# Small one-input reductions added between the Vector engine's one-hot batches of the first three node-tile pairs

A Trainium2 kernel in raw Bass, reviewed for correctness before it was run.

## The reference

~~~python
import numpy as np
import jax
import jax.numpy as jnp
def _softmax(x, axis=-1):
    return jax.nn.softmax(x, axis=axis)
def _gelu(x):
    return jax.nn.gelu(x, approximate=True)
def _silu(x):
    return jax.nn.silu(x)
def _sigmoid(x):
    return jax.nn.sigmoid(x)
def _layernorm(x, axis=-1, eps=1e-05):
    m = jnp.mean(x, axis=axis, keepdims=True)
    v = jnp.var(x, axis=axis, keepdims=True)
    return (x - m) / jnp.sqrt(v + eps)
def _scatter_add(tgt, idx, src, axis=0):
    return tgt.at[idx].add(src)
def _segment_sum(src, seg, n):
    return jax.ops.segment_sum(src, seg, n)
kernel_name = 'mk_gnn_preln_d1_gnn_r8_1a4c0d'
def setup_inputs(seed: int=0):
    np.random.seed(seed)
    _w = jnp.asarray
    def _rec_inputs():
        import jax
        import jax.numpy as jnp
        _gk = jax.random.key(seed)
        x = -0.0005121 + 1.001 * jax.random.normal(jax.random.fold_in(_gk, 1), (6250, 64), jnp.float32)
        _s = jax.random.randint(jax.random.fold_in(_gk, 2), (100000,), 0, 6250, jnp.int32)
        _d = jax.random.randint(jax.random.fold_in(_gk, 3), (100000,), 0, 6250, jnp.int32)
        _loop = jnp.arange(6250, dtype=jnp.int32)
        src = jnp.concatenate([_s, _d, _loop])
        dst = jnp.concatenate([_d, _s, _loop])
        _o = jnp.argsort(dst, stable=True)
        src = src[_o]
        dst = dst[_o]
        edge_attr_64 = -8.16379e-05 + 0.999858 * jax.random.normal(jax.random.fold_in(_gk, 12), (206250, 64), jnp.float32)
        return (x, src, dst, edge_attr_64)
    x, src, dst, edge_attr_64 = _rec_inputs()
    def _L0_gnn_setup():
        import jax, jax.numpy as jnp
        import numpy as np
        N_NODES = 6250
        N_EDGES = 200000
        HID = 64
        key = jax.random.key(seed)
        ks = jax.random.split(key, 8)
        node_feat = jax.random.normal(ks[0], (N_NODES, HID), dtype=jnp.float32)
        edge_feat = jax.random.normal(ks[1], (N_EDGES, HID), dtype=jnp.float32)
        src = jax.random.randint(ks[2], (N_EDGES,), 0, N_NODES, dtype=jnp.int32)
        dst = jax.random.randint(ks[3], (N_EDGES,), 0, N_NODES, dtype=jnp.int32)
        s1 = 1.0 / np.sqrt(HID)
        s2 = 1.0 / np.sqrt(2 * HID)
        W1 = jax.random.uniform(ks[4], (HID, 2 * HID), jnp.float32, -s1, s1)
        b1 = jax.random.uniform(ks[5], (2 * HID,), jnp.float32, -s1, s1)
        W2 = jax.random.uniform(ks[6], (2 * HID, HID), jnp.float32, -s2, s2)
        b2 = jax.random.uniform(ks[7], (HID,), jnp.float32, -s2, s2)
        return {'node_feat': node_feat, 'edge_feat': edge_feat, 'src': src, 'dst': dst, 'W1': W1, 'b1': b1, 'W2': W2, 'b2': b2}
    _L0_gnn_all = _L0_gnn_setup()
    _L0_gnn_in = {k: v for k, v in _L0_gnn_all.items() if k in ('W1', 'b1', 'W2', 'b2')}
    del _L0_gnn_all
    return {'x': x, 'src': src, 'dst': dst, 'edge_attr_64': edge_attr_64, 'L0_gnn_W1': _L0_gnn_in['W1'], 'L0_gnn_b1': _L0_gnn_in['b1'], 'L0_gnn_W2': _L0_gnn_in['W2'], 'L0_gnn_b2': _L0_gnn_in['b2']}
def reference(x, src, dst, edge_attr_64, L0_gnn_W1, L0_gnn_b1, L0_gnn_W2, L0_gnn_b2):
    import jax
    import jax.numpy as jnp
    def _L0_gnn_ref(node_feat, edge_feat, src, dst, W1, b1, W2, b2):
        import jax, jax.numpy as jnp
        import numpy as np
        N_NODES = 6250
        N_EDGES = 200000
        HID = 64
        msg = node_feat[src] + edge_feat
        agg = jax.ops.segment_sum(msg, dst, num_segments=node_feat.shape[0])
        h = jax.nn.relu(agg @ W1 + b1)
        return h @ W2 + b2
    h = jnp.maximum(_layernorm(x, axis=-1), 0.0)
    x = x + _L0_gnn_ref(h, edge_attr_64, src, dst, L0_gnn_W1, L0_gnn_b1, L0_gnn_W2, L0_gnn_b2)
    return x
_drawn_inputs = setup_inputs
def setup_inputs(seed=0):
    import zlib
    import numpy as np
    out = dict(_drawn_inputs(seed))
    spreads = {}
    factors = {'L0_gnn_b1': 7.07, 'L0_gnn_b2': 3.761}
    for name, (base, spread) in spreads.items():
        noise = np.random.default_rng([zlib.crc32(name.encode()), seed]).standard_normal(out[name].shape)
        drawn = base * np.exp(spread * noise) if base else spread * noise
        out[name] = jnp.asarray(drawn.astype(out[name].dtype))
    for name, factor in factors.items():
        out[name] = (out[name] * factor).astype(out[name].dtype)
    return out
~~~

## The kernel before

This version passed the check below.

Parts that the change does not touch are left out, as marked.

~~~python
import numpy as np
import concourse.bass as bass
from concourse import mybir
from contextlib import ExitStack
def build_gnn_layer(nc, x, src, dst, edge, w1, b1, w2, b2, out):
    f32, i32, bf16 = mybir.dt.float32, mybir.dt.int32, mybir.dt.bfloat16
    ALU = mybir.AluOpType
    ACT = mybir.ActivationFunctionType
    AX = mybir.AxisListType
    P = 128
    N, F = x.shape
    E = dst.shape[0]
    HID = w1.shape[1]
    EPS = 1e-5
    NT = -(-N // P)
    NLAST = N - (NT - 1) * P
    SLOTS = 64
    LAST = NT // 2
    DTS = LAST + 1
    HALF = 56
    assert NT % 2 == 1 and 2 * HALF >= NLAST and HALF % 8 == 0
    ROWP, STEP = 125, 66
    PER = E // ROWP
    PR = PER // STEP
    ROWS = ROWP * PR
    assert ROWS * STEP == E
    ROWS_16, LAST_16 = 112, 96
    CK, KK, W = 18, 2, 24
    CHUNK = P * KK
    RANGE = CK * CHUNK
    SLOT_EDGES = 4
    PIECE = 3
    PIECES = CK // PIECE
    TILES_E = CK * KK
    BATCH = 26
    ROUNDS, STEPS = 5, 15
    HI = 50
    FAR_NODE = -1.0
    LO_SHIFT, LO_BIT, HI_BITS = 9, 0x80, 0x40000000
    LO_STEP = 1 << LO_SHIFT
    BATCHES = [[26, 26, 26, 25, 25], [19, 19, 18]]
    assert sum(BATCHES[0]) == P and sum(BATCHES[1]) == HALF and max(BATCHES[0]) == BATCH
    def batches_of(j):
        return len(BATCHES[j // LAST])
    def batch_pairs(j, b):
        return BATCHES[j // LAST][b]
    def batch_first(j, b):
        return sum(BATCHES[j // LAST][:b])
    def batch_index(j, b):
        return ROUNDS * j + b
    def steps_of(j):
        return 3 * batches_of(j)
# ... lines 53 to 58 left out
    def counted_after(n):
        j = min(n // ROUNDS, LAST)
        return step_index(j, 3 * (n - ROUNDS * j) + 2) + 1
    def tiles_in(j):
        return 2 if j < LAST else 1
# ... lines 64 to 68 left out
    h_dram = nc.dram_tensor("h_rows", (P * NT, F), f32, kind="Internal").ap()
    comb_dram = nc.dram_tensor("comb_rows", (E + SLOTS, 2), i32, kind="Internal").ap()
    ctx = ExitStack()
    with ctx:
        def sb(name, shape, dt=f32):
            return ctx.enter_context(nc.sbuf_tensor(name, shape, dt))
        def ps(name, shape, dt=f32):
            return ctx.enter_context(nc.psum_tensor(name, shape, dt))
        def sem(name):
            return ctx.enter_context(nc.semaphore(name))
        x_sb = sb("x_sb", [P, NT, F])
        h_sb = sb("h_sb", [P, NT, F])
        h_parts = sb("h_parts", [P, NT, 3, F], bf16)
        counts = [sb(f"counts{b}", [P, NT, 2 * P], bf16) for b in range(2)]
        arena = [counts[b][:, :, :].rearrange("p s q -> p (s q)") for b in range(2)]
        edges = [sb(f"edges{b}", [P, CK, KK * F]) for b in range(SLOT_EDGES)]
        e_hot = [sb(f"e_hot{b}", [P, TILES_E, W]) for b in range(2)]
        lo_hot = [sb(f"lo_hot{b}", [P, BATCH, P], bf16) for b in range(2)]
        hi_hot = [sb(f"hi_hot{b}", [P, BATCH, HI], bf16) for b in range(2)]
        dst_sb = sb("dst_sb", [ROWP, PER + 1], i32)
        comb_sb = arena[0][0:ROWP, 0:4 * PER]
        src_sb = lo_hot[1][:, :, :].rearrange("p i w -> p (i w)")[0:ROWP, 0:2 * PER].bitcast(i32)
        a_eq = arena[0][0:ROWP, 4 * PER:4 * PER + PR * HI]
        assert 4 * PER + PR * HI <= NT * 2 * P and 2 * PER <= BATCH * P
        sq_sb = arena[1][:, 0:2 * NT * F].bitcast(f32).rearrange("p (t f) -> p t f", f=F)
        l_hot = arena[1][0:ROWP, 2 * NT * F:2 * NT * F + PR * P]
        a_lt = arena[1][0:ROWP, 2 * NT * F + PR * P:2 * NT * F + PR * (P + HI)]
        assert 2 * NT * F + PR * (P + HI) <= NT * 2 * P
        agg = arena[0].bitcast(f32)
        comb_words = comb_sb.bitcast(i32).rearrange("p (e q) -> p e q", q=2)[:, :, 0]
        lo_words = e_hot[0][:, :, :].rearrange("p i w -> p (i w)")[:, 0:P].bitcast(i32)
        comb_nodes = comb_sb.bitcast(f32).rearrange("p (e q) -> p e q", q=2)[:, :, 1]
        rest_sb = sq_sb
        def tops(ap):
            return ap[:, :, :].rearrange("p t f -> p (t f)").bitcast(bf16).rearrange("p (t f q) -> p t f q", t=NT, q=2)[:, :, :, 1]
        out_of_order = h_sb[0:ROWP, :, :].rearrange("p t f -> p (t f)")[:, 0:PER]
        first_a = sb("first_a", [ROWP, PR], i32)
        first_b = sb("first_b", [ROWP, PR], i32)
        first_af = sb("first_af", [ROWP, PR, 2], bf16)
        first_bf = sb("first_bf", [ROWP, PR, 2], bf16)
        row_i = sb("row_i", [P, NT], i32)
        row_base = sb("row_base", [P, NT])
        rp_f = sb("rp_f", [P, NT + 1])
        cnt = [sb(f"cnt{b}", [P, 2]) for b in range(2)]
        node_f = sb("node_f", [P, NT + 1])
        g2 = [sb(f"g2_{b}", [P, 2, STEP], i32) for b in range(2)]
        below = [sb(f"below{b}", [P, 2, STEP], bf16) for b in range(2)]
        ell_idx = [sb(f"ell_idx{b}", [P, 2], i32) for b in range(2)]
        ell = [sb(f"ell{b}", [P, 2, SLOTS, 2], i32) for b in range(2)]
        hi_m = [sb(f"hi_m{b}", [P, 2 * SLOTS], bf16) for b in range(2)]
        codes = [sb(f"codes{b}", [P, 2, P, 2], bf16) for b in range(2)]
        r0_f = sb("r0_f", [1, NT])
        r0_i = sb("r0_i", [1, NT], i32)
        dst_rows = [sb(f"dst_rows{b}", [2 * CK, CHUNK], i32) for b in range(2)]
        rel_rows = [sb(f"rel_rows{b}", [2 * CK, CHUNK]) for b in range(2)]
        tile_base = sb("tile_base", [2 * CK, 1])
        rel_sb = [sb(f"rel_sb{b}", [P, 2, CK, KK]) for b in range(2)]
        pad_sb = sb("pad_sb", [SLOTS, 2])
        low_row = sb("low_row", [P, 2, CK])
        win_tab = sb("win_tab", [P, 2, CK, W])
        iota_lo = sb("iota_lo", [P, P], bf16)
        iota_hi = sb("iota_hi", [P, HI], bf16)
        lo_table = sb("lo_table", [P, P], bf16)
        hi_table = sb("hi_table", [P, HI], bf16)
        iota_w = sb("iota_w", [P, W])
        iota_p = sb("iota_p", [P, 1])
        low_raw = sb("low_raw", [P, 20])
        ones = sb("ones", [P, 2 * P])
        ones_b = sb("ones_b", [P, P], bf16)
        wide = sb("wide", [P, 2 * P])
        ident = wide[:, P - 1:2 * P - 1]
        next_a, next_b = wide[:, P:2 * P], wide[:, 0:P]
        ident_b = sb("ident_b", [P, P], bf16)
        mean = sb("mean", [P, NT])
        var = sb("var", [P, NT])
        std = sb("std", [P, NT])
        rstd = sb("rstd", [P, NT])
        eps_col = sb("eps_col", [P, 1])
        w1_sb = sb("w1_sb", [2 * F, HID])
        w2_sb = sb("w2_sb", [HID, F])
        b1_col = sb("b1_col", [HID, 1])
        b2_all = sb("b2_all", [P, F])
        agg_sb = sb("agg_sb", [P, 2 * P])
        hid_sb = sb("hid_sb", [P, 2 * P])
        o_sb = [sb(f"o_sb{b}", [P, 2, F]) for b in range(2)]
        far_w = sb("far_w", [P, 6])
        far_t = sb("far_t", [P, 6])
        far_d = sb("far_d", [P, 3, NT])
        far_c = sb("far_c", [P, 2, 2, CK])
        worst = sb("worst", [P, 1])
        flag_f = sb("flag_f", [1, 1])
        flag_i = sb("flag_i", [1, 1], i32)
        g_dst = sb("g_dst", [P, 1], i32)
        g_src = sb("g_src", [P, 1], i32)
        g_rel = sb("g_rel", [P, 1])
        g_far = sb("g_far", [P, 1])
        g_hot = e_hot[0][:, :, :].rearrange("p i w -> p (i w)")[:, 0:P]
        g_msg = e_hot[1][:, :, :].rearrange("p i w -> p (i w)")[:, 0:2 * F].rearrange("p (m f) -> p m f", m=2)
        count_ps = [ps(f"count_ps{b}", [P, 2, 512]) for b in range(3)]
        sum_ps = [ps(f"sum_ps{b}", [P, 512]) for b in range(2)]
        def hid_ps(f):
            return sum_ps[f % 2][:, 0:2 * P]
        def out_ps(f):
            return sum_ps[f % 2][:, 2 * P:2 * P + 2 * F]
        def codes_ps(j):
            return sum_ps[(j + 1) % 2][:, 3 * P:4 * P].bitcast(bf16)
        def rel_ps(j):
            return sum_ps[j % 2][:, 0:KK * 2 * CK]
        row_ps = sum_ps[0][:, 0:NT]
        shift_ps = sum_ps[LAST % 2][:, 260:261]
        next_ps = sum_ps[LAST % 2][:, 264:264 + NT]
        base_ps = sum_ps[LAST % 2][:, 320:320 + NT]
        worst_ps = sum_ps[(LAST + 1) % 2][:, 3 * P:4 * P]
        SLICES = 4
        CUTS = [NT * s // SLICES for s in range(SLICES + 1)]
        ACT_SLICES = 2
        dst_in, next_in, w_in = sem("dst_in"), sem("next_in"), sem("w_in")
        src_in = sem("src_in")
        x_zero = sem("x_zero")
        x_in = [sem(f"x_in{s}") for s in range(SLICES)]
        const_made, pool_step, dve_step = sem("const_made"), sem("pool_step"), sem("dve_step")
        comb_made, comb_out = sem("comb_made"), sem("comb_out")
        first_made, rows_found, rows_made_idx = sem("first_made"), sem("rows_found"), sem("rows_made_idx")
        mean_made, centered, mean_sub, squared, var_made, std_made = (
            sem("mean_made"), sem("centered"), sem("mean_sub"), sem("squared"), sem("var_made"), sem("std_made"))
        h_made, h_out, part_made, rest_made = sem("h_made"), sem("h_out"), sem("part_made"), sem("rest_made")
        rest_in_parts = sem("rest_in_parts")
        bias_added = sem("bias_added")
        rows_in = [sem("rows_in0"), sem("rows_in1")]
        below_made, cnt_made, rp_made = sem("below_made"), sem("cnt_made"), sem("rp_made")
        shifted, shift_made = sem("shifted"), sem("shift_made")
        idx_made, r0_set, r0_made = sem("idx_made"), sem("r0_set"), sem("r0_made")
        ell_in = [sem("ell_in0"), sem("ell_in1")]
        matched, turned, codes_made = sem("matched"), sem("turned"), sem("codes_made")
        hots_made, counted, copied = sem("hots_made"), sem("counted"), sem("copied")
        dst_rows_in = [sem("dst_rows_in0"), sem("dst_rows_in1")]
        rel_made, rel_turned, rel_copied, e_hots = sem("rel_made"), sem("rel_turned"), sem("rel_copied"), sem("e_hots")
        edges_in = [sem(f"edges_in{b}") for b in range(SLOT_EDGES)]
        edges_done, sums_done = sem("edges_done"), sem("sums_done")
        agg_copied, hid_made, relu_made = sem("agg_copied"), sem("hid_made"), sem("relu_made")
        rows_made, rows_added = sem("rows_made"), sem("rows_added")
        rows_out = [sem("rows_out0"), sem("rows_out1")]
        far_found, far_read, worst_made, worst_turned, flag_made = (
            sem("far_found"), sem("far_read"), sem("worst_made"), sem("worst_turned"), sem("flag_made"))
        def bc(ap, shape):
            return ap.to_broadcast(shape)
        with nc.Block() as block:
# ... lines 216 to 302 left out
            def _(act):
# ... lines 304 to 329 left out
                def take_codes(j):
                    act.wait_ge(turned, j + 1)
                    if j >= 2:
                        act.wait_ge(hots_made, batch_index(j - 1, 0))
                    nc.scalar.copy(codes[j % 2][:, :, :, :],
                                   bc(codes_ps(j).rearrange("p (c i o) -> p c i o", c=2, o=1), [P, 2, P, 2])
# ... lines 336 to 370 left out
                for j in range(DTS + 1):
# ... lines 372 to 379 left out
                    for u in range(steps_of(j) if j < DTS else 0):
                        copy_counts(j, u)
                        if u == 2 and f >= 0:
                            relu(f)
                        if j == 0 and u == 2:
                            take_part(1)
                        if u == 8:
                            take_rel(j)
                        if u == 8 and j + 1 < DTS:
                            take_codes(j + 1)
                relu(DTS - 2)
# ... lines 391 to 393 left out
            def _(pool):
# ... lines 395 to 414 left out
                table(iota_p[:, :], [[0, 1]], 0, 1)
                table(iota_w[:, :], [[1, W]], 0)
                table(low_raw[:, :], [[31, 5], [8, 4]], -8)
                chain(table(node_f[:, :], [[P, NT + 1]], 0, 1))
# ... lines 419 to 423 left out
                def edge_tables():
                    last_shift = float(NLAST - (31 * 4 + 16))
                    nc.gpsimd.tensor_scalar(tile_base[:, :], iota_p[0:2 * CK, :], float(CK), None, ALU.is_ge)
                    nc.gpsimd.tensor_scalar(low_row[:, 0, :], low_raw[:, 0:CK], 0.0, float(P - W), ALU.max, ALU.min)
                    chain(nc.gpsimd.tensor_scalar(low_row[:, 1, :], low_raw[:, 0:CK], last_shift, 0.0, ALU.add, ALU.max))
                    nc.gpsimd.tensor_scalar(tile_base[:, :], tile_base[:, :], float(P), None, ALU.mult)
                    chain(nc.gpsimd.tensor_scalar(low_row[:, 1, :], low_row[:, 1, :], float(P - W), None, ALU.min))
                    for v in range(2):
                        last = nc.gpsimd.tensor_tensor(
                            win_tab[:, v, :, :],
                            bc(iota_w[:, :].rearrange("p (o w) -> p o w", o=1), [P, CK, W]),
                            bc(low_row[:, v, :].rearrange("p (c o) -> p c o", o=1), [P, CK, W]), ALU.add)
                    chain(last)
# ... lines 437 to 452 left out
                def gather_slots(j):
# ... lines 454 to 458 left out
                    for h in range(2):
                        rows = HALF if j == LAST and h == 1 else P
                        nc.gpsimd.indirect_dma_start(
                            out=ell[j % 2][0:rows, h, :, :].rearrange("p s w -> p (s w)"), out_offset=None,
# ... lines 463 to 503 left out
            def _(dve):
# ... lines 505 to 512 left out
                def sum_features(s):
                    at = slice(CUTS[s], CUTS[s + 1])
                    dve.wait_ge(x_in[s], 16 * x_slice_dmas(s))
                    chain(nc.vector.tensor_reduce(mean[:, at], x_sb[:, at, :], AX.X, ALU.add))
                def negative_mean(s):
                    at = slice(CUTS[s], CUTS[s + 1])
# ... lines 519 to 525 left out
                def variance(s):
                    at = slice(CUTS[s], CUTS[s + 1])
                    dve.wait_ge(squared, s + 1)
                    nc.vector.tensor_reduce(var[:, at], sq_sb[:, at, :], AX.X, ALU.add).then_inc(var_made, 1)
                def reciprocal_root():
                    dve.wait_ge(std_made, 1)
                    chain(nc.vector.reciprocal(rstd[:, :], std[:, :]))
                def normalize(first, last):
                    for s in range(first, last):
                        part = h_sb[:, CUTS[s]:CUTS[s + 1], :]
                        nc.vector.scalar_tensor_tensor(out=part, in0=part, scalar=0.0, in1=per_node(rstd, s),
                                                       op0=ALU.max, op1=ALU.mult).then_inc(h_made, 1)
                def find_rows():
                    dve.wait_ge(dst_in, 32)
# ... lines 540 to 548 left out
                        return nc.vector.tensor_tensor(
                            out_ap.rearrange("p (k w t) -> p k w t", w=width // 2, t=2),
                            bc(table_ap.rearrange("p (o w t) -> p o w t", o=1, t=2), [ROWP, PR, width // 2, 2]),
                            bc(values[:, :, :].rearrange("p k (o t) -> p k o t", o=1), [ROWP, PR, width // 2, 2]), op)
                    against(l_hot, iota_lo[0:ROWP, :], first_bf, P, ALU.is_gt)
                    against(a_eq, iota_lo[0:ROWP, 0:HI], first_af, HI, ALU.is_equal)
                    against(a_lt, iota_lo[0:ROWP, 0:HI], first_af, HI, ALU.is_gt).then_inc(first_made, 1)
                def pack_src():
                    dve.wait_ge(src_in, 32)
                    nc.vector.tensor_scalar(comb_words, src_sb, LO_SHIFT, HI_BITS + LO_BIT, ALU.logical_shift_left,
                                            ALU.bitwise_or).then_inc(comb_made, 1)
                def take_rows():
                    dve.wait_ge(rows_found, 1)
                    chain(nc.vector.tensor_scalar(row_base[:, :], row_ps, -1.0, 0.0, ALU.add, ALU.max))
                    nc.vector.tensor_copy(row_i[:, :], row_base[:, :]).then_inc(rows_made_idx, 1)
                    dve.wait_ge(rows_made_idx, 1)
                    chain(nc.vector.tensor_scalar(row_base[:, :], row_base[:, :], float(STEP), None, ALU.mult))
                def find_below(j):
                    n = tiles_in(j)
                    dve.wait_ge(rows_in[j % 2], 32 * (j // 2) + 16 * n)
                    nodes = node_f[:, 2 * j:2 * j + n].rearrange("p (h o) -> p h o", o=1)
                    nc.vector.tensor_tensor(below[j % 2][:, 0:n, :], g2[j % 2][:, 0:n, :],
                                            bc(nodes, [P, n, STEP]), ALU.is_lt).then_inc(below_made, 1)
                def count_below(j):
                    n = tiles_in(j)
                    find_below(j)
                    dve.wait_ge(below_made, j + 1)
                    nc.vector.tensor_reduce(cnt[j % 2][:, 0:n], below[j % 2][:, 0:n, :], AX.X, ALU.add).then_inc(cnt_made, 1)
                def rest_of_h():
                    dve.wait_ge(h_made, SLICES)
                    nc.vector.tensor_tensor(rest_sb, h_sb[:, :, :], tops(h_sb), ALU.subtract).then_inc(rest_made, 1)
                def rest_of_rest():
                    dve.wait_ge(rest_made, 1)
                    nc.vector.tensor_tensor(h_parts[:, :, 2, :], rest_sb, tops(rest_sb), ALU.subtract
                                            ).then_inc(rest_in_parts, 1)
                def set_pointers(j):
                    n = tiles_in(j)
                    dve.wait_ge(cnt_made, j + 1)
                    nc.vector.tensor_tensor(ell_idx[j % 2][:, 0:n], cnt[j % 2][:, 0:n], row_base[:, 2 * j:2 * j + n],
                                            ALU.add).then_inc(idx_made, 1)
                    nc.vector.tensor_tensor(rp_f[:, 2 * j:2 * j + n], cnt[j % 2][:, 0:n], row_base[:, 2 * j:2 * j + n],
                                            ALU.add).then_inc(rp_made, 1)
                def match(j):
                    dve.wait_ge(ell_in[j % 2], 32 * (j // 2 + 1))
                    if j >= 2:
                        dve.wait_ge(turned, j - 1)
                    words = ell[j % 2][:, :, :, :].rearrange("p h s w -> p (h s w)")
                    nodes, his = words.bitcast(f32)[:, 1::2], words.bitcast(bf16)[:, 1::4]
                    for h in range(2):
                        at = slice(h * SLOTS, (h + 1) * SLOTS)
                        col = 2 * j + h
                        last = nc.vector.scalar_tensor_tensor(out=hi_m[j % 2][:, at], in0=nodes[:, at],
                                                              scalar=node_f[:, col:col + 1], in1=his[:, at],
                                                              op0=ALU.not_equal, op1=ALU.add)
                    last.then_inc(matched, 1)
                def hots(j, b):
                    n = batch_index(j, b)
                    pairs = batch_pairs(j, b)
                    first = batch_first(j, b)
                    dve.wait_ge(codes_made, j + 1)
                    if n >= 2:
                        dve.wait_ge(counted, counted_after(n - 2))
                    def one(out_ap, table_ap, which, width):
                        return nc.vector.tensor_tensor(
                            out_ap.rearrange("p i (a t) -> p i a t", t=2),
                            bc(table_ap.rearrange("p (o a t) -> p o a t", o=1, t=2), [P, pairs, width // 2, 2]),
                            bc(codes[j % 2][:, which, first:first + pairs, :].rearrange("p i (o t) -> p i o t", o=1),
                               [P, pairs, width // 2, 2]), ALU.is_equal)
                    one(lo_hot[n % 2][:, 0:pairs, :], lo_table[:, :], 0, P)
                    one(hi_hot[n % 2][:, 0:pairs, :], hi_table[:, :], 1, HI).then_inc(hots_made, 1)
                def edge_hots(m, h):
                    dve.wait_ge(rel_copied, m + 1)
                    t = 2 * m + h
                    if m >= 1:
                        dve.wait_ge(edges_done, t - 1)
                    nc.vector.tensor_tensor(
                        e_hot[h][:, :, :].rearrange("p (c k) w -> p c k w", k=KK),
                        bc(win_tab[:, m // LAST, :, :].rearrange("p c (o w) -> p c o w", o=1), [P, CK, KK, W]),
                        bc(rel_sb[m % 2][:, h, :, :].rearrange("p c (k o) -> p c k o", o=1), [P, CK, KK, W]),
                        ALU.is_equal).then_inc(e_hots, 1)
                def add_rows(f):
                    n = tiles_in(f)
                    dve.wait_ge(rows_made, f + 1)
                    dve.wait_ge(bias_added, f + 1)
                    if f >= 2:
                        dve.wait_ge(rows_out[f % 2], 16 * (f // 2))
                    nc.vector.tensor_tensor(o_sb[f % 2][:, 0:n, :],
                                            out_ps(f)[:, 0:n * F].rearrange("p (h f) -> p h f", f=F),
                                            x_sb[:, 2 * f:2 * f + n, :], ALU.add).then_inc(rows_added, 1)
                def limits():
                    nc.vector.memset(far_t[:, 0:1], float(SLOTS))
                    nc.vector.memset(far_t[:, 5:6], 0.0)
                    for v in range(2):
                        nc.vector.tensor_scalar(far_c[:, v, 0, :], low_row[:, v, :], float(W - 1), iota_p[:, 0:1],
                                                ALU.add, ALU.is_lt)
                        last = nc.vector.tensor_scalar(far_c[:, v, 1, :], low_row[:, v, :], iota_p[:, 0:1], None, ALU.is_le)
                    chain(last)
                    chain(nc.vector.tensor_reduce(far_t[:, 1:5], far_c[:, :, :, :], AX.X, ALU.add))
                    nc.vector.tensor_scalar(far_t[:, 1:5:2], far_t[:, 1:5:2], -float(CHUNK), None, ALU.mult)
                    chain(nc.vector.tensor_scalar(far_t[:, 2:5:2], far_t[:, 2:5:2], float(CHUNK), None, ALU.mult))
                def how_far():
                    dve.wait_ge(far_found, 1)
                    nc.vector.tensor_tensor(far_d[:, 0, :], next_ps, rp_f[:, 0:NT], ALU.subtract)
                    chain(nc.vector.tensor_tensor(far_d[:, 1, :], base_ps, rp_f[:, 0:NT], ALU.subtract))
                    dve.sem_inc(far_read, 1)
                    dve.wait_ge(h_out, 16)
                    dve.wait_ge(next_in, 32)
                    nc.vector.memset(far_w[:, :], 0.0)
                    chain(nc.vector.tensor_tensor(out_of_order, dst_sb[:, 0:PER], dst_sb[:, 1:PER + 1], ALU.is_gt))
                    nc.vector.tensor_reduce(far_w[0:ROWP, 5:6], out_of_order, AX.X, ALU.max)
                    chain(nc.vector.tensor_tensor(far_d[:, 2, :], far_d[:, 0, :], far_d[:, 1, :], ALU.subtract))
                    nc.vector.tensor_reduce(far_w[:, 0:1], far_d[:, 0, :], AX.X, ALU.max)
                    nc.vector.tensor_reduce(far_w[:, 1:3], far_d[:, 1:3, 0:NT - 1], AX.X, ALU.max)
                    chain(nc.vector.tensor_copy(far_w[:, 3:5], far_d[:, 1:3, NT - 1]))
                    chain(nc.vector.tensor_tensor(far_w[:, :], far_w[:, :], far_t[:, :], ALU.subtract))
                    nc.vector.tensor_reduce(worst[:, :], far_w[:, :], AX.X, ALU.max).then_inc(worst_made, 1)
                def make_flag():
                    dve.wait_ge(worst_turned, 1)
                    chain(nc.vector.tensor_reduce(flag_f[:, :], worst_ps[0:1, :], AX.X, ALU.max))
                    chain(nc.vector.tensor_scalar(flag_f[:, :], flag_f[:, :], 0.0, 1.0, ALU.max, ALU.min))
                    nc.vector.tensor_copy(flag_i[:, :], flag_f[:, :]).then_inc(flag_made, 1)
                nc.vector.memset(x_sb[:, NT - 1, :], 0.0).then_inc(x_zero, 1)
                nc.vector.memset(eps_col[:, :], EPS)
                find_rows()
                pack_src()
                sum_features(0)
                take_rows()
                negative_mean(0).then_inc(mean_made, 1)
                sum_features(1)
                negative_mean(1).then_inc(mean_made, 1)
                for s in range(ACT_SLICES, SLICES):
                    subtract_mean(s)
                variance(0)
                count_below(0)
                set_pointers(0)
                for s in range(1, SLICES):
                    variance(s)
                count_below(1)
                set_pointers(1)
                reciprocal_root()
                normalize(0, ACT_SLICES)
                match(0)
                normalize(ACT_SLICES, SLICES)
                dve.wait_ge(const_made, 3)
                for j in range(DTS):
                    for b in range(batches_of(j)):
                        hots(j, b)
                        if j == 0 and b == 0:
                            rest_of_h()
                        if j == 0 and b == 2:
                            rest_of_rest()
                        if b == 0 and j >= 1:
                            edge_hots(j - 1, 0)
                        if b == 1 and j >= 1:
                            edge_hots(j - 1, 1)
                        if b == 2 and j + 1 < DTS:
                            match(j + 1)
                        if b == min(3, batches_of(j) - 1) and j >= 2:
                            add_rows(j - 2)
                        if b == 4 and j == LAST - 2:
                            dve.wait_ge(shifted, 1)
                            nc.vector.tensor_copy(ell_idx[LAST % 2][0:HALF, 1:2], shift_ps[0:HALF, :]).then_inc(shift_made, 1)
                        if b == (1 if j + 2 < LAST else 0) and j + 2 < DTS:
                            count_below(j + 2)
                        if b == (2 if j + 2 < LAST else 1) and j + 2 < DTS:
                            set_pointers(j + 2)
                edge_hots(DTS - 1, 0)
                limits()
                how_far()
                add_rows(DTS - 2)
                make_flag()
                add_rows(DTS - 1)
            @block.tensor
            def _(pe):
                pe.wait_ge(first_made, 1)
                for k in range(PR):
                    nc.tensor.matmul(row_ps, l_hot[:, k * P:(k + 1) * P], a_eq[:, k * HI:k * HI + NT],
                                     start=(k == 0), stop=False, skip_group_check=True)
                for k in range(PR):
                    last = nc.tensor.matmul(row_ps, ones_b[0:ROWP, :], a_lt[:, k * HI:k * HI + NT],
                                            start=False, stop=(k == PR - 1), skip_group_check=True)
                last.then_inc(rows_found, 1)
                pe.wait_ge(const_made, 2)
                def turn_codes(j):
                    pe.wait_ge(matched, j + 1)
                    if j >= 1:
                        pe.wait_ge(codes_made, j)
                    if j >= 3:
                        pe.wait_ge(rows_added, j - 2)
                    los = ell[j % 2][:, :, :, :].rearrange("p h s w -> p (h s w)").bitcast(bf16)[:, 0::4]
                    nc.tensor.transpose(codes_ps(j)[:, 0:P], los, ident_b[:, :])
                    nc.tensor.transpose(codes_ps(j)[:, P:2 * P], hi_m[j % 2][:, :], ident_b[:, :]).then_inc(turned, 1)
                def turn_rel(j):
                    n = tiles_in(j) * CK
                    pe.wait_ge(rel_made, j + 1)
                    if j >= 1:
                        pe.wait_ge(rel_copied, j)
                    if j >= 2:
                        pe.wait_ge(rows_added, j - 1)
                    for k in range(KK):
                        last = nc.tensor.transpose(rel_ps(j)[:, k * 2 * CK:k * 2 * CK + n],
                                                   rel_rows[j % 2][0:n, k:CHUNK:KK], ident[0:n, 0:n])
                    last.then_inc(rel_turned, 1)
                def count(j, u):
                    g = step_index(j, u)
                    n = batch_index(j, u // 3)
                    if u % 3 == 0:
                        pe.wait_ge(hots_made, n + 1)
                    if g >= 3:
                        pe.wait_ge(copied, g - 2)
                    a, b = step_pairs(j, u)
                    for i in range(b - a):
                        for h in range(2):
                            rows = slice(h * SLOTS, (h + 1) * SLOTS)
                            last = nc.tensor.matmul(count_ps[u % 3][:, h, i * NT:(i + 1) * NT],
                                                    lo_hot[n % 2][rows, a + i, :], hi_hot[n % 2][rows, a + i, 0:NT],
                                                    start=True, stop=True)
                    last.then_inc(counted, 1)
# ... lines 767 to 797 left out
                raw = [31 * (c // 4) + 8 * (c % 4) - 8 for c in range(CK)]
                lows = [[min(max(r, 0), P - W) for r in raw],
                        [min(max(r + NLAST - (31 * 4 + 16), 0), P - W) for r in raw]]
                def hidden(f):
                    cols = 2 * P if f < LAST else 2 * HALF
# ... lines 803 to 814 left out
                HIGH = [0, 20, 20, 40, 40, 49]
                LOW = [0, 0, 5, 5, 17, 49]
                assert HIGH[-1] == NT and LOW[-1] == NT
                turn_codes(0)
                for j in range(DTS + 1):
                    m, f = j - 1, j - 2
                    for v in range(ROUNDS):
                        for u in range(3 * v, 3 * v + 3):
                            if j < DTS and u < steps_of(j):
                                count(j, u)
                        if f >= 0 and v == 0:
                            if f == 0:
                                pe.wait_ge(w_in, 80)
                            hidden(f)
                        if f >= 0 and v == 1:
                            rows(f)
                        if m >= 0:
# ... lines 832 to 844 left out
                            high_sums(m, range(HIGH[v], HIGH[v + 1]))
                            if v % 2 == 1 and v // 2 < tiles_in(m):
                                edge_sums(m, v // 2, range(TILES_E))
                            if LOW[v] < LOW[v + 1]:
                                last = low_sums(m, range(LOW[v], LOW[v + 1]))
                            if v == ROUNDS - 1:
                                last.then_inc(sums_done, 1)
                        if v == 2 and j + 1 < DTS:
                            turn_codes(j + 1)
                        if v == 2 and j < DTS:
                            turn_rel(j)
                        if j == LAST - 2 and v == 3:
                            pe.wait_ge(rp_made, DTS)
                            pe.wait_ge(codes_made, LAST)
                            pe.wait_ge(rel_copied, LAST - 1)
                            nc.tensor.matmul(shift_ps[0:P - HALF, :], ident[:, HALF:P], rp_f[:, NT - 1:NT],
                                             start=True, stop=True).then_inc(shifted, 1)
                        if j == LAST and v == 3:
                            pe.wait_ge(r0_set, LAST)
                            pe.wait_ge(rel_copied, DTS)
                            nc.tensor.matmul(next_ps, next_a, rp_f[:, 0:NT], start=True, stop=False)
                            nc.tensor.matmul(next_ps, next_b, rp_f[:, 1:NT + 1], start=False, stop=True)
                            nc.tensor.matmul(base_ps, ones[0:1, 0:P], r0_f[0:1, :], start=True, stop=True
                                             ).then_inc(far_found, 1)
                        if j == DTS and v == 2:
                            pe.wait_ge(worst_made, 1)
                            pe.wait_ge(rows_added, DTS - 1)
# ... lines 872 to 880 left out
        G_TILES = E // P
        G_TWICE = (G_TILES + 1) * P - E
# ... lines 883 to 999 left out
def kernel(**inputs):
# ... lines 1001 to 1005 left out
    for name in names:
        a = np.ascontiguousarray(inputs[name])
        arrays[f"in_{name}"] = a
        args.append(nc.dram_tensor(f"in_{name}", a.shape, mybir.dt.from_np(a.dtype), kind="ExternalInput").ap())
    args.append(nc.dram_tensor("out_0", inputs["x"].shape, mybir.dt.float32, kind="ExternalOutput").ap())
# ... lines 1011 to 1013 left out
~~~

## The change

In the first three node-tile pairs, the Vector engine runs long back-to-back `tensor_tensor` compares with two SBUF inputs, while the Pool engine is still preparing gathers. The change adds `one_input(n)`, a short `tensor_reduce` of `iota_w` into its own column of a new scratch tensor `unread`, after three chosen batches in each of those pairs. It has a single SBUF input and gives Pool work a point between the two-input compares at which to take the shared SBUF port. Nothing reads the result, so the arithmetic of the layer stays as it was.

~~~diff
--- before.py
+++ after.py
@@ -138,8 +138,9 @@
         wide = sb("wide", [P, 2 * P])
         ident = wide[:, P - 1:2 * P - 1]
         next_a, next_b = wide[:, P:2 * P], wide[:, 0:P]
         ident_b = sb("ident_b", [P, P], bf16)
+        unread = sb("unread", [P, 3 * ROUNDS])
         mean = sb("mean", [P, NT])
         var = sb("var", [P, NT])
         std = sb("std", [P, NT])
         rstd = sb("rstd", [P, NT])
@@ -615,8 +616,10 @@
                             bc(codes[j % 2][:, which, first:first + pairs, :].rearrange("p i (o t) -> p i o t", o=1),
                                [P, pairs, width // 2, 2]), ALU.is_equal)
                     one(lo_hot[n % 2][:, 0:pairs, :], lo_table[:, :], 0, P)
                     one(hi_hot[n % 2][:, 0:pairs, :], hi_table[:, :], 1, HI).then_inc(hots_made, 1)
+                def one_input(n):
+                    nc.vector.tensor_reduce(unread[:, n:n + 1], iota_w[:, :], AX.X, ALU.max)
                 def edge_hots(m, h):
                     dve.wait_ge(rel_copied, m + 1)
                     t = 2 * m + h
                     if m >= 1:
@@ -692,8 +695,10 @@
                 dve.wait_ge(const_made, 3)
                 for j in range(DTS):
                     for b in range(batches_of(j)):
                         hots(j, b)
+                        if j < 3 and b in ((1, 3, 4), (0, 2, 3), (0, 2, 3))[j]:
+                            one_input(batch_index(j, b))
                         if j == 0 and b == 0:
                             rest_of_h()
                         if j == 0 and b == 2:
                             rest_of_rest()
~~~

## The check

The check is the build for the chip, then a run in the instruction-level simulator with its race detector on. The run must end, and the outputs must be finite and agree with the reference within bounds. The ways it can end:

A. it passes
B. a data race: two accesses to the same memory (SBUF, PSUM or DRAM) that nothing orders, a PSUM bank conflict among them
C. a semaphore race: a wait that different increments can meet, or an increment or clear that is not ordered with a wait and can change what the wait sees
D. deadlock or hang: instructions wait on each other for ever, whether the build finds the cycle, the simulator stops, or the run times out
E. NaN or inf turns up in an output or on the way
F. wrong values: finite, but they differ from the reference by more than the check allows
G. a read of memory that was never written or still holds another tile's data, or an access out of bounds
H. the build refuses the kernel: no space, an operand or instruction that the hardware rules do not allow, or a check of the builder such as low-precision accumulation
I. the chip stops the program with an error

## The review, before the run

**Source `iota_w`, the place that deserves the least trust.** Pool writes it with `table(iota_w[:, :], [[1, W]], 0)`, which has no increment visible here. Two lines later comes `chain(table(node_f[:, :], ...))`, and Pool's own reader in `edge_tables` relies on that chain to cover `iota_w`.

Vector had no direct read of `iota_w` in the code shown, so its ordering has to be traced afresh. The helper runs after `dve.wait_ge(const_made, 3)`, but the lines that raise `const_made` are hidden, so that wait alone is not proof.

A second path exists. `count_below(0)` and `count_below(1)` run earlier on Vector and wait on `rows_in`. Those increments come from row gathers that take the pointers `row_i`, and the gather helpers are defined after the `node_f` chain in Pool's stream. Pool therefore waits for `node_f` before issuing them.

`find_below` already reads `node_f` under this ordering. `iota_w` precedes `node_f` on the same queue, so its write is covered too. All 128 partitions and all 24 columns are written, so no NaN is read. No later write to `iota_w` is visible.

**Destination `unread`.** Its shape is `[P, 3 * ROUNDS]`, 15 columns. The index is `batch_index(j, b) = 5*j + b`. The calls use 1, 3, 4, then 5, 7, 8, then 10, 12, 13. The maximum is 13, each column is written once, and nothing reads them. There is no RAW, WAR or WAW pair. The tensor has its own allocation and is not a view of `arena`, `e_hot` or `lo_hot`.

**Trip condition.** `j < 3` short-circuits before the three-tuple is indexed. For those trips `batches_of(j)` is 5, so every listed `b` occurs.

**Semaphores.** `one_input` has neither a wait nor an increment. The counts of `dve_step`, `hots_made`, `edges_done`, `matched` and the rest are unchanged. `hots` still puts `hots_made` on the `hi_hot` compare itself, so PE's `pe.wait_ge(hots_made, n + 1)` means the same. No wait can be met by a different increment, and no new cycle is possible.

**Same-engine ordering.** According to the Trainium skill's VectorE page, the pipeline drain does not make a read-after-write safe. The new instruction consumes nothing Vector produced and produces nothing Vector consumes. Existing pairs keep their waits: `find_below` to the reduce goes through `below_made`, and `rest_of_h` to `rest_of_rest` through `rest_made`.

**PSUM.** The helper touches no bank. It only delays Vector slightly. The Vector reads of `sum_ps` in `add_rows` are bracketed by `rows_made` and `rows_added`. PE's reuse waits on `rows_added` in `turn_codes` and `turn_rel`. These are ordered by semaphore, not by timing.

**Shape and dtype.** The operands are fp32 `[128, 24]` to `[128, 1]` with `AX.X` and `ALU.max`. This is the same form as the existing `tensor_reduce(worst[:, :], far_w[:, :], AX.X, ALU.max)`. Both operands start at partition 0, so no quadrant rule applies. A max reduction raises no low-precision accumulation concern.

**Space.** The tensors listed total about 188,400 bytes per partition: arenas 50,176, edges 36,864, `h_parts` 18,816, `x_sb` and `h_sb` 25,088, `lo_hot` 13,312, and the remainder smaller. Another 60 bytes leaves a wide margin below roughly 208 KiB usable. Later tensors shift by 60 bytes or its padded size, which keeps fp32 alignment.

**Port sharing.** The skill's SBUF page says a two-SBUF-input Vector instruction contends with Pool reads, while `tensor_reduce` on trn2 never does. The addition changes timing only.

**Numerics.** No value on the path to `out` depends on `unread`.

The residual risk is a hidden ordering of Pool's tables.

Chances: A 95%, B 2%, C 0.5%, D 0.5%, E 0.3%, F 0.4%, G 0.6%, H 0.6%, I 0.1%.

Forecast: A

## The result

The version passed the check. It also gave the right result on a Trainium2 chip.

## An earlier try

An earlier version of this change failed with a data race:

~~~text
RaceCondition: Single-core race (core 0)
WRITE(spare) without proper synchronization with prior op WRITE(spare) which is DVE instruction #45, but this WRITE is only synchronized with DVE instructions through #42.
Prior Instruction I-4593 : DVE TensorReduce out=[dt.float32@spare_set:[[1, 128], [1, 1]]] in=[dt.float32@iota_w_set:[[24, 128], [1, 24]]] op=AluOpType.max axis=AxisListType.X 
Current Instruction I-4599 : DVE TensorReduce out=[dt.float32@spare_set:[[1, 128], [1, 1]]] in=[dt.float32@iota_w_set:[[24, 128], [1, 24]]] op=AluOpType.max axis=AxisListType.X 
~~~

From that version to this one:

~~~diff
--- before.py
+++ after.py
@@ -133,19 +133,19 @@
         iota_w = sb("iota_w", [P, W])
         iota_p = sb("iota_p", [P, 1])
         low_raw = sb("low_raw", [P, 20])
         ones = sb("ones", [P, 2 * P])
         ones_b = sb("ones_b", [P, P], bf16)
         wide = sb("wide", [P, 2 * P])
         ident = wide[:, P - 1:2 * P - 1]
         next_a, next_b = wide[:, P:2 * P], wide[:, 0:P]
         ident_b = sb("ident_b", [P, P], bf16)
-        spare = sb("spare", [P, 1])
+        unread = sb("unread", [P, 3 * ROUNDS])
         mean = sb("mean", [P, NT])
         var = sb("var", [P, NT])
         std = sb("std", [P, NT])
         rstd = sb("rstd", [P, NT])
         eps_col = sb("eps_col", [P, 1])
         w1_sb = sb("w1_sb", [2 * F, HID])
         w2_sb = sb("w2_sb", [HID, F])
         b1_col = sb("b1_col", [HID, 1])
         b2_all = sb("b2_all", [P, F])
@@ -611,20 +611,20 @@
                         dve.wait_ge(counted, counted_after(n - 2))
                     def one(out_ap, table_ap, which, width):
                         return nc.vector.tensor_tensor(
                             out_ap.rearrange("p i (a t) -> p i a t", t=2),
                             bc(table_ap.rearrange("p (o a t) -> p o a t", o=1, t=2), [P, pairs, width // 2, 2]),
                             bc(codes[j % 2][:, which, first:first + pairs, :].rearrange("p i (o t) -> p i o t", o=1),
                                [P, pairs, width // 2, 2]), ALU.is_equal)
                     one(lo_hot[n % 2][:, 0:pairs, :], lo_table[:, :], 0, P)
                     one(hi_hot[n % 2][:, 0:pairs, :], hi_table[:, :], 1, HI).then_inc(hots_made, 1)
-                def one_input():
-                    nc.vector.tensor_reduce(spare[:, :], iota_w[:, :], AX.X, ALU.max)
+                def one_input(n):
+                    nc.vector.tensor_reduce(unread[:, n:n + 1], iota_w[:, :], AX.X, ALU.max)
                 def edge_hots(m, h):
                     dve.wait_ge(rel_copied, m + 1)
                     t = 2 * m + h
                     if m >= 1:
                         dve.wait_ge(edges_done, t - 1)
                     nc.vector.tensor_tensor(
                         e_hot[h][:, :, :].rearrange("p (c k) w -> p c k w", k=KK),
                         bc(win_tab[:, m // LAST, :, :].rearrange("p c (o w) -> p c o w", o=1), [P, CK, KK, W]),
                         bc(rel_sb[m % 2][:, h, :, :].rearrange("p c (k o) -> p c k o", o=1), [P, CK, KK, W]),
@@ -690,20 +690,20 @@
                 set_pointers(1)
                 reciprocal_root()
                 normalize(0, ACT_SLICES)
                 match(0)
                 normalize(ACT_SLICES, SLICES)
                 dve.wait_ge(const_made, 3)
                 for j in range(DTS):
                     for b in range(batches_of(j)):
                         hots(j, b)
-                        if j < 3:
-                            one_input()
+                        if j < 3 and b in ((1, 3, 4), (0, 2, 3), (0, 2, 3))[j]:
+                            one_input(batch_index(j, b))
                         if j == 0 and b == 0:
                             rest_of_h()
                         if j == 0 and b == 2:
                             rest_of_rest()
                         if b == 0 and j >= 1:
                             edge_hots(j - 1, 0)
                         if b == 1 and j >= 1:
                             edge_hots(j - 1, 1)
                         if b == 2 and j + 1 < DTS:
~~~

## Which parts matter

Each of these was run through the same check:

- the change without its part at lines 696 to 696 (from `if j == 0 and b == 0:`) of the kernel before: passed the check

## Why

**The destination decides the case.** Each call writes `unread[:, n:n + 1]` with `n = batch_index(j, b) = 5*j + b`. The selected batches give columns 1, 3 and 4, then 5, 7 and 8, then 10, 12 and 13. All nine differ, and 13 is below the 15 columns of `[P, 3 * ROUNDS]`. No shown line reads `unread`, so no pair of accesses to one byte needs an order.

**The earlier try shows the slip.** It had `spare = sb("spare", [P, 1])` and called `one_input()` after every batch of the first three trips. The report says the later write "is only synchronized with DVE instructions through #42", while the earlier write was #45. Both were reductions on the Vector engine. Program order on one queue did not count as order for the detector, even though nothing reads the value.

The numbers fit trip `j == 0`, from `b == 0` to `b == 1`, if each wait takes one instruction number. After reduction I-4593 come:
- the `h_made` wait and the subtraction of `rest_of_h`;
- the `codes_made` wait of `hots(0, 1)` and its two compares;
- the next reduction, I-4599.

The wait `dve.wait_ge(h_made, SLICES)` covers Vector work only up to the last `normalize`, which would be #42. The two compares of `hots(0, 0)` would then be #43 and #44, and the reduction #45.

**Fewer calls alone would probably not have been enough (not run).**
- In trip 0 the call at `b == 1` is followed by `count_below(2)`, whose `below_made` wait covers it before the call at `b == 3`.
- Between the calls at `b == 3` and `b == 4` stands only `hots(0, 4)`. Its `counted_after(2)` wait reaches back to batch 2's compares, which precede the reduction of batch 3.
- One shared column would therefore still have an unordered pair there. Separate columns remove the need for a wait between these writes.

**The source `iota_w`.** Pool writes it before `chain(table(node_f[:, :], ...))`. Vector reads it after `dve.wait_ge(const_made, 3)` and after the `rows_in` waits in `find_below`. The run passed with the race detector on, so the read is ordered. The lines that raise `const_made` are left out, so it is not settled which of these waits gives the order.

**The semaphores.** `one_input` waits on nothing and increments nothing. `hots_made` stays on the `hi_hot` compare, so PE's `pe.wait_ge(hots_made, n + 1)` keeps its count. Attaching an increment of `hots_made` to the reduction would have shifted that count (not run).

**The trip condition.** `j < 3` is tested before the tuple is indexed, and those trips have five batches, so every listed `b` occurs.

**The run with a part left out.** Without the call inserted before `if j == 0 and b == 0:`, the kernel also passed. The added tensor and the uncalled helper do no harm by themselves. That run does not show whether the call helps speed, and no timing is shown.

## On a chip

The simulator pass leaves open how the added reductions change the timing between Vector and Pool on their shared SBUF port; the Trainium skill's SBUF page says `tensor_reduce` on trn2 never contends for it. The chip run gave the right result, which supports the values and nothing about speed.

## The review in hindsight

The forecast was right. The deciding step was "The maximum is 13, each column is written once, and nothing reads them. There is no RAW, WAR or WAW pair." The earlier try failed on exactly the write-after-write that this step rules out.

The iota_w paragraph did not rest on `const_made` alone, because its increments are left out, and looked for a second path through `rows_in`. The passing run agrees that the read is ordered, without showing which path counts.

One gap is real. The same-engine paragraph argues from what the new instruction consumes and produces. It never says that two of the new reductions would need a wait between them if they shared a column, so the reason for the 15-column shape goes unstated. The waits in `hots` show it: `counted_after(n - 2)` does not cover a reduction issued after batch `n - 1`.

## What to carry to other kernels

When an instruction whose result nobody reads is put into a loop with hand-written semaphores, check its output against its own earlier trips. The race detector rejected two unordered writes from the same engine to one unread column. Give each call its own bytes, or find a wait that covers the previous call, and check separately that its source is ordered on the engine that now reads it.
